# A change to a kernel

A Trainium2 kernel in raw Bass for eight cores. Each change is traced through the code before it is run; then its result is given, and at the end why.

## The inputs

From the reference program:

~~~python
kernel_name = 'mk_xattn_seq_d2_seqx_r4_d8e294'
~~~

The reference program's inputs, by name, type and shape, before any split over the cores:

~~~text
x: float32 [8, 256, 512]
ctx_2048: float32 [8, 256, 512]
L0_xattn_Wq: float32 [32, 256]
L0_xattn_bq: float32 [32]
L0_xattn_Wk: float32 [32, 256]
L0_xattn_bk: float32 [32]
L0_xattn_Wv: float32 [256, 256]
L0_xattn_bv: float32 [256]
L1_xattn_ln1_w: float32 [512]
L1_xattn_ln1_b: float32 [512]
L1_xattn_ln2_w: float32 [512]
L1_xattn_ln2_b: float32 [512]
L1_xattn_maa_x: float32 [512]
L1_xattn_maa_w1: float32 [512, 160]
L1_xattn_maa_w2: float32 [5, 32, 512]
L1_xattn_maa_stack: float32 [1, 5, 512]
L1_xattn_time_decay: float32 [512]
L1_xattn_td_w1: float32 [512, 64]
L1_xattn_td_w2: float32 [64, 512]
L1_xattn_u: float32 [32, 16, 1]
L1_xattn_Wr: float32 [512, 512]
L1_xattn_Wk: float32 [512, 512]
L1_xattn_Wv: float32 [512, 512]
L1_xattn_Wg: float32 [512, 512]
L1_xattn_Wo: float32 [512, 512]
L1_xattn_gn_w: float32 [512]
L1_xattn_gn_b: float32 [512]
L1_xattn_ffn_maa_k: float32 [512]
L1_xattn_ffn_maa_r: float32 [512]
L1_xattn_Wfk: float32 [512, 512]
L1_xattn_Wfr: float32 [512, 512]
L1_xattn_Wfv: float32 [512, 512]
~~~

## The kernel

This version passes the check below. Parts that the changes do not touch are left out, as marked.

~~~python
from contextlib import ExitStack
import concourse.bass as bass
from concourse import mybir
ALU = mybir.AluOpType
ACT = mybir.ActivationFunctionType
AX_X, AX_XY = mybir.AxisListType.X, mybir.AxisListType.XY
F32 = mybir.dt.float32
NCORES = 8
P = 128
TOK, E = 256, 512
NH = 2
T = TOK // NH
# ... lines 13 to 15 left out
SL = E // P
G = D // SL
DM, DD = 32, 64
NMIX = 5
MIX_K, MIX_W, MIX_V, MIX_R, MIX_G = range(NMIX)
# ... lines 21 to 34 left out
VECS = ["ln1_w", "ln1_b", "maa_x", "time_decay", "u", "gn_w", "gn_b", "ln2_w", "ln2_b", "ffn_k", "ffn_r"]
# ... lines 36 to 48 left out
AT = {use: i for i, use in enumerate(FRONT)}
FILLS = {"load": 12, "shift": 4, "h": 2}
_INS = ["wqk", "bqk", "ctx", "x", "wv", "consts", "heads", "state", "maa_w1", "maa_w2", "td_w1", "td_w2",
        "Wv", "Wk", "Wr", "Wg", "Wo", "Wfk", "Wfr", "Wfv"]
def xattn_rwkv_kernel(nc, io, out_dram):
    with ExitStack() as ctx:
        def sb(name, *shape):
            return ctx.enter_context(nc.sbuf_tensor(name, list(shape), F32))
        def sem(name):
            return ctx.enter_context(nc.semaphore(name))
# ... lines 59 to 72 left out
        w_proj = {n: sb(n, P, SL, SL, P) for n in ["Wr", "Wk", "Wv", "Wg", "Wfk"]}
# ... lines 74 to 76 left out
        vecs = {n: consts[:, VEC0 + i * SL:VEC0 + (i + 1) * SL] for i, n in enumerate(VECS)}
# ... lines 78 to 81 left out
        eps_col = sb("eps_col", P, 1)
        half_neg = sb("half_neg", P, 1)
# ... lines 84 to 92 left out
        x_res = sb("x_res", P, NH, E)
# ... lines 94 to 100 left out
        xx = xm[MIX_G]
# ... lines 102 to 114 left out
        ln2_stat, ln2_mv, ln2_var, ln2_rstd = sb("ln2_stat", P, NH, 6), sb("ln2_mv", P, NH, 2), sb("ln2_var", P, NH), sb("ln2_rstd", P, NH)
        ln2_neg_mean, ln2_shift = sb("ln2_neg_mean", P, 1), sb("ln2_shift", P, 1)
        xn2 = xn
        xc, sx2 = xa, sx
        xk2, xr2 = ctx_in[:, :, :].rearrange("p a (c t) -> p (a c) t", t=TOK), x_in[:, :, :].rearrange("p a (c t) -> p (a c) t", t=TOK)
# ... lines 120 to 126 stand in the diff
        decay_bank = (bank[5], bank[1])
        var_of, rstd_of = xcT_bank[:, 0:T], xcT_bank[:, T:2 * T]
        fr_bank, fv_bank = (bank[0], xcT_bank), (bank[5], bank[1])
        fk_bank = (bank[2], bank[7], bank[3], bank[4])
        shift_bank = wo_bank
# ... lines 132 to 147 left out
        w_landed = {n: sem(f"{n}_landed") for n in ["Wv", "Wk", "Wr", "Wg", "Wo", "Wfk", "Wfr", "Wfv"]}
# ... lines 149 to 154 left out
        scores_filled, max_ready, exp_ready, sum_inv_ready = sem("scores_filled"), sem("max_ready"), sem("exp_ready"), sem("sum_inv_ready")
        attn_ready, attnT_filled = sem("attn_ready"), sem("attnT_filled")
        attnT_ready = [sem(f"attnT{n}_ready") for n in range(NT)]
# ... lines 158 to 164 stand in the diff
        mixed = [sem(f"mixed{f}") for f in range(NMIX)]
        xm_ready = [sem(f"xm{f}_ready") for f in range(NMIX)]
        slot_filled, slot_mixed, xv_ready = sem("slot_filled"), sem("slot_mixed"), sem("xv_ready")
# ... lines 168 to 177 left out
        bonus_cross_ready, r_mod_ready = sem("bonus_cross_ready"), sem("r_mod_ready")
        sq_ready, var_filled, gstd_ready, grstd_ready = (sem(n) for n in ["sq_ready", "var_filled", "gstd_ready", "grstd_ready"])
        weighted, normed, gated, wo_filled, x1_ready = (sem(n) for n in ["weighted", "normed", "gated", "wo_filled", "x1_ready"])
# ... lines 181 to 187 stand in the diff
            "stat2_ready", "mv2_ready", "lvar2_ready", "lrstd2_ready", "xn2_ready"])
        fk1_filled = sem("fk1_filled")
        xcT_filled, xc_ready, sx2_ready, xk2_ready, xr2_ready = (sem(n) for n in ["xcT_filled", "xc_ready", "sx2_ready", "xk2_ready", "xr2_ready"])
# ... lines 191 to 197 left out
        def drained(h, use):
            if use == "k":
                return k_second_ready, KEYS_READY[h]
            if use == "v":
                return v_ready, SL + 1
            if h == 0 and use in ("v0", "v1", "v2", "v3"):
                return v_ready, int(use[1]) + 1
            if use == "m2":
                return (xm_ready[MIX_V], 1) if h > 0 else (slot_mixed, SL)
            if use == "td2" and h == 0:
                return rate_ready, 1
            if use == "td2s":
                return rate_ready, SL
            s, per = DRAINED[use]
            return s, (h + 1) * per
        def front_bank(h, use):
            return bank[FRONT_BANKS[h, use]]
        def filled(h, use):
            return AT[h, use] + 1
# ... lines 217 to 233 left out
        def _(sp):
# ... lines 235 to 253 left out
            load(w_proj["Wg"][:], io["Wg"], w_landed["Wg"])
# ... lines 255 to 262 left out
            for h in range(NH):
                for c, cols in enumerate(FV_COLS):
                    sp.wait_ge(out_ready, h * len(FV_COLS) + c + 1)
                    sp.dma_start(out_dram[toks(h), cols], x_res[:, h, cols]).then_inc(out_stored, 16)
# ... lines 267 to 270 left out
        def _(pe):
# ... lines 272 to 320 left out
            def claim(h, use):
                ps = FRONT_BANKS[h, use]
                before = [u for u in FRONT[:AT[h, use]] if FRONT_BANKS[u] == ps]
# ... lines 324 to 326 left out
            def front_xnT(h):
# ... lines 328 to 331 left out
                last.then_inc(front_filled, 1)
            def front_w1_first():
# ... lines 334 to 338 left out
                last.then_inc(front_filled, 1)
            def front_w1(h):
# ... lines 341 to 344 left out
                last.then_inc(front_filled, 1)
            def mix(h, *group):
                pe.wait_ge(ha_ready, h + 1)
                ps = [slots(claim(h, f"m{f}")) for f in group]
                for s in range(SL):
                    for f, of in zip(group, ps):
                        lo = f * DM % P
                        w2, hid = maa_w2a, h_a
                        early = (h, f) == (0, MIX_V) and s in VALUE_SLOT_BANK
                        into = bank[VALUE_SLOT_BANK[s]][:, 0:T] if early else of[:, s, :]
                        last = mm(into, w2[lo:lo + DM, s, :], hid[lo:lo + DM, toks(h)], start=True, stop=True)
                        if early:
                            last.then_inc(slot_filled, 1)
                        if s == SL - 1:
                            last.then_inc(front_filled, 1)
            def first_values():
                for s in range(SL):
                    pe.wait_ge(values_centred, s + 1)
                    pe.wait_ge(xv_ready, s + 1)
                    for o in range(SL):
                        ps = claim(0, f"v{o}") if s == 0 else front_bank(0, f"v{o}")
                        for slot, b in VALUE_SLOT_BANK.items():
                            if s == 0 and b == FRONT_BANKS[0, f"v{o}"]:
                                pe.wait_ge(slot_mixed, slot + 1)
# ... lines 369 to 375 stand in the diff
                x = xm[MIX_V] if (h, f) == (1, MIX_G) else xm[f]
# ... lines 377 to 384 stand in the diff
                for to in range(G):
                    last = mm(ps[H * to:H * (to + 1), :], ident[:, H * g:H * (g + 1)], v_sb[:, :, toks(0)], start=True, stop=True)
                last.then_inc(front_filled, 1)
            def td_hidden(h):
                pe.wait_ge(xm_ready[MIX_W], h + 1)
                ps = claim(h, "td1")
                mixing_input = xx if h == 0 else xx1
                for s in range(SL):
                    mm(ps[0:DD, 0:T], td_w1[:, s, :], xm[MIX_W][:, s, :], start=(s == 0), stop=(s == SL - 1))
                    last = mm(ps[DD:DD + DM, 0:T], maa_w1[:, s, P:NMIX * DM], mixing_input[:, s, :], start=(s == 0), stop=(s == SL - 1))
                last.then_inc(front_filled, 1)
            def first_decay():
                pe.wait_ge(tw_ready, 1)
                ps = slots(claim(0, "td2"))
                mm(ps[:, 0, :], td_w2[:, 0, :], tw[:, toks(0)], start=True, stop=True).then_inc(front_filled, 1)
            def decay_and_gate(h):
                pe.wait_ge(tw_ready, h + 1)
                use, slots_of = ("td2s", range(1, SL)) if h == 0 else ("td2", range(SL))
                ps, of_gate = slots(claim(h, use)), slots(claim(h, "m4"))
                for s in range(SL):
                    if s in slots_of:
                        decay = mm(ps[:, s, :], td_w2[:, s, :], tw[:, toks(h)], start=True, stop=True)
                        if s == SL - 1:
                            decay.then_inc(front_filled, 1)
                    last = mm(of_gate[:, s, :], maa_w2b[:, s, :], h_b[:, toks(h)], start=True, stop=True)
                last.then_inc(front_filled, 1)
            def wkv_bonus(h):
                pe.wait_ge(w_heads, 16)
                pe.wait_ge(v_ready, SL + 1)
                pe.wait_ge(bonus_cross_ready, h + 1)
                for s in range(SL):
                    last = mm(head_bank[:, 0:T + HT], head_sum, bonus[:, s, :], start=(s == 0), stop=(s == SL - 1))
                last.then_inc(bonus_filled, 1)
# ... lines 418 to 434 left out
            def head_variance(h):
                for s in range(SL):
                    pe.wait_ge(sq_ready, h * SL + s // PAIR * PAIR + PAIR)
                    last = mm(var_of, head_mean, sq[:, s, toks(h)], start=(s == 0), stop=(s == SL - 1))
                last.then_inc(var_filled, 1)
            def token_sum(ps, x, w, slots_of, first, last, cols=slice(0, E)):
                for s in slots_of:
                    done = mm(ps[:, cols], x[:, s], w[:, s, cols], start=(first and s == slots_of[0]), stop=(last and s == slots_of[-1]))
# ... lines 443 to 449 stand in the diff
            def back_bias(h, slots_of, cols=slice(0, E)):
                pe.wait_ge(w_landed["Wo"], 16)
                pe.wait_ge(gate_b_ready, SL)
                token_sum(wo_bank, gate_b[:, :, toks(h)], w_tok["Wo"], slots_of, False, False, cols)
            def back_wo(h):
                for s in range(SL):
                    pe.wait_ge(normed, SL + s + 1 if h > 0 else SL)
                    last = mm(wo_bank[:, :], yw[:, s, toks(h)], w_tok["Wo"][:, s, :], start=False, stop=(s == SL - 1))
                last.then_inc(wo_filled, 1)
            def back_xcT(h):
                pe.wait_ge(xn2_ready, h + 1)
                for s in range(SL):
                    last = nc.tensor.transpose(slots(xcT_bank)[:, s, :], xn2[:, h, s * P:(s + 1) * P], ident)
                last.then_inc(xcT_filled, 1)
            def back_shift(h):
                pe.wait_ge(shift_diff_ready, 1)
                pe.wait_ge(xn2_ready, h + 1)
                for s in range(SL):
                    last = mm(slots(shift_bank)[:, s, 1:T], xn2[:, h, s * P:(s + 1) * P], shift_diff[:, 1:T], start=True, stop=True)
                last.then_inc(shift_filled, 1)
            def back_fk(outs):
# ... lines 471 to 477 stand in the diff
                if outs[-1] == SL - 1:
                    last.then_inc(front_filled, 1)
            def back_fk_by_slot():
                for s in range(SL):
                    pe.wait_ge(xk2_ready, SL + s + 1)
                    for o in range(SL):
                        if s == 0 and o == 0:
                            pe.wait_ge(relu_ready, 1)
                        last = mm(fk_bank[o][:, 0:T], w_proj["Wfk"][:, s, o, :], xk2[:, s, toks(1)], start=(s == 0), stop=(s == SL - 1))
                        if s == SL - 1:
                            last.then_inc(fk1_filled, 1)
            def back_fr(h):
# ... lines 490 to 496 stand in the diff
                pe.wait_ge(w_landed["Wfv"], 16)
                pe.wait_ge(kk_ready, (h + 1) * SL)
# ... lines 499 to 522 left out
            mix(0, MIX_V, MIX_W, MIX_K, MIX_R)
# ... lines 524 to 527 left out
            project(0, "k0", "Wk", MIX_K, range(0, 1))
# ... lines 529 to 533 left out
            project(0, "k", "Wk", MIX_K, range(1, SL))
            front_w1(1)
            mix(1, MIX_V, MIX_K)
            project(0, "r", "Wr", MIX_R)
            project(1, "v", "Wv", MIX_V)
            mix(1, MIX_W, MIX_R)
            project(1, "k", "Wk", MIX_K)
            wkv_bonus(0)
# ... lines 542 to 544 left out
            wkv_bonus_out(0)
            project(0, "g", "Wg", MIX_G)
            wkv_reduce(0, 1)
# ... lines 548 to 559 stand in the diff
            back_shift(0)
# ... lines 561 to 569 stand in the diff
            back_fv(0, 0)
            back_xcT(1)
            back_fv(0, 1)
# ... lines 573 to 577 left out
        def _(dve):
            v = nc.vector
            def attention():
                dve.wait_ge(w_bqk, 16)
                dve.wait_ge(q_filled, 1)
                v.tensor_scalar(q_blocks, q_bank[:, 0:P], bqk[:, 0:1], None, ALU.add).then_inc(q_ready, 1)
# ... lines 584 to 602 left out
            def value_sums(s):
                if s == 0:
                    dve.wait_ge(w_landed["Wv"], 16)
                v.tensor_reduce(value_sum[:, s, :], w_proj["Wv"][:, s, :, :].rearrange("p o (g h) -> p h o g", h=H), AX_XY, ALU.add).then_inc(value_summed, 1)
            def first_state():
                dve.wait_ge(w_state, 16)
                of = state0.rearrange("p (s j) -> p s j", j=D)
                v.tensor_reduce(state_sum[:, :], of, AX_X, ALU.add).then_inc(state_summed, 1)
                dve.wait_ge(state_summed, 1)
                v.scalar_tensor_tensor(pairs[:, :, :, 0].rearrange("p (s c) r -> p s (c r)", s=SL), state_sum[:, :].unsqueeze(2).to_broadcast([P, SL, D]), -1.0 / D, of, ALU.mult, ALU.add)\
# ... lines 613 to 616 left out
            def invert(n):
                dve.wait_ge(exp_ready, n + 1)
                v.reciprocal(sum_inv[:, n:n + 1], row_sum[:, n:n + 1]).then_inc(sum_inv_ready, 1)
# ... lines 620 to 622 left out
            def attention_residual(h):
                dve.wait_ge(w_const, 16)
                dve.wait_ge(attn_filled, h + 1)
                v.scalar_tensor_tensor(x_res[:, h, :], out_bank[h][:, :], bv[:, h:h + 1], x_in[:, h, :], ALU.add, ALU.add).then_inc(x_mid_ready, 1)
            def normalise(dst, h, mean, inv_std, done):
                v.tensor_scalar(dst[:, h, :].rearrange("p (s g h) -> p h g s", s=SL, g=G), x_res[:, h, :].rearrange("p (h g s) -> p h g s", s=SL, g=G),
                                mean, inv_std, ALU.subtract, ALU.mult).then_inc(done, 1)
            def front_ln(h):
                dve.wait_ge(x_mid_ready, h + 1)
                v.bn_stats(ln_stat[:, h, :], x_res[:, h, :]).then_inc(stat_ready, 1)
# ... lines 633 to 637 left out
                v.tensor_scalar(ln_var[:, h:h + 1], ln_mv[:, h, 1:2], EPS, None, ALU.add).then_inc(lvar_ready, 1)
            def front_ln_apply(h):
                dve.wait_ge(first_std_ready, 1)
                v.reciprocal(ln_rstd[:, 0:1], ln_var[:, 0:1]).then_inc(lrstd_ready, 1)
                dve.wait_ge(lrstd_ready, h + 1)
                normalise(xn, h, ln_mv[:, h, 0:1], ln_rstd[:, h:h + 1], xn_ready)
            def front_tokens(h):
                dve.wait_ge(w_const, 16)
                dve.wait_ge(xa_prev_ready, 1)
                for s in range(SL):
                    now = xa[:, s, h * T + 1:(h + 1) * T + 1]
                    dve.wait_ge(xa_ready, s + 1)
                    v.tensor_tensor(sx[:, s, toks(h)], xa[:, s, h * T:(h + 1) * T], now, ALU.subtract).then_inc(sx_ready, 1)
                    dve.wait_ge(sx_ready, s + 1)
                    v.scalar_tensor_tensor(xx[:, s, :], sx[:, s, toks(h)], vecs["maa_x"][:, s:s + 1], now, ALU.mult, ALU.add).then_inc(xx_ready, 1)
            def mix(h, f):
                if h > 0:
                    dve.wait_ge(sx1_ready, SL)
                ps = slots(front_bank(h, f"m{f}"))
                dve.wait_ge(front_filled, filled(h, f"m{f}"))
                for s in range(SL):
                    v.scalar_tensor_tensor(ps[:, s, :], ps[:, s, :], maa_stack[:, f, s:s + 1], sx[:, s, toks(h)], ALU.add, ALU.mult).then_inc(mixed[f], 1)
                done = h + 1 if f != MIX_V else 1
                dve.wait_ge(mixed[f], done * SL)
                v.tensor_tensor(xm[f][:, :, :], ps, xa[:, :, h * T + 1:(h + 1) * T + 1], ALU.add).then_inc(xm_ready[f], 1)
            def mix_gate(h):
                if h > 0:
                    dve.wait_ge(sx1_ready, SL)
                    dve.wait_ge(front_filled, filled(1, "v"))
# ... lines 667 to 694 left out
            def first_key():
# ... lines 696 to 698 left out
                v.tensor_tensor(firsts(k_mod[:, some, toks(0)]), firsts(k_sb[:, some, toks(0)]), seconds(w_tok1[:, some, toks(0)]), ALU.mult).then_inc(k_first0_ready, 1)
            def decay_of_pairs(h):
                some = slice(1, SL) if h == 0 else slice(0, SL)
                dve.wait_ge(w_ready, 2 + h)
                v.tensor_tensor(pair_decay[:, h, some, 1:T1], firsts(w_tok1[:, some, toks(h)]), seconds(w_tok1[:, some, toks(h)]), ALU.mult).then_inc(pair_decay_ready, 1)
            def wkv_bonus(h):
                dve.wait_ge(k_ready, KEYS_READY[h])
                dve.wait_ge(front_filled, filled(h, "r"))
                if h > 0:
                    dve.wait_ge(bonus_filled, h)
                ps = slots(front_bank(h, "r"))
                dve.wait_ge(uk_ready, (h + 1) * SL)
                v.tensor_tensor(bonus[:, :, 0:T], ps, bonus[:, :, 0:T], ALU.mult).then_inc(bonus_ready, SL)
                v.tensor_tensor(bonus[:, :, T:T + HT], seconds(ps), firsts(k_sb[:, :, toks(h)]), ALU.mult).then_inc(bonus_cross_ready, 1)
            def wkv_receptance(h):
# ... lines 714 to 717 left out
                v.tensor_tensor(seconds(ps), seconds(ps), firsts(w_tok1[:, :, toks(h)]), ALU.mult).then_inc(r_mod_ready, 1)
            def wkv_bonus_v(h):
                dve.wait_ge(bonus_filled, h + 1)
                if h > 0:
                    dve.wait_ge(reduced, SL)
                dve.wait_ge(front_filled, filled(1, "td1"))
                c_row = head_bank[:, 0:T].unsqueeze(1).to_broadcast([P, SL, T])
                v.tensor_tensor(bonus_v[:, :, toks(h)], v_sb[:, :, toks(h)], c_row, ALU.mult).then_inc(bonus_v_ready, 1)
                c_row = head_bank[:, T:T + HT].unsqueeze(1).to_broadcast([P, SL, HT])
                v.tensor_tensor(bonus_v2[:, :, :], firsts(v_sb[:, :, toks(h)]), c_row, ALU.mult).then_inc(bonus_v_ready, 1)
            def first_products():
# ... lines 729 to 732 left out
                v.tensor_tensor(states[:, 0, 0:SL, :], vrep[:, 0, :, toks(0)], k_row, ALU.mult).then_inc(kv_ready, 1)
                dve.wait_ge(front_filled, filled(0, "spread1"))
                v.tensor_tensor(states[:, 0, SL:2 * SL, :], slots(front_bank(0, "spread1")), k_row, ALU.mult).then_inc(kv_ready, 1)
            def wkv_add(h, c):
                dve.wait_ge(kv_ready, GP)
                v.tensor_tensor(*add_operands(h, c), ALU.add).then_inc(added, 1)
            def wkv_scan(h, c):
                n = h * SL + c // (G // GP)
                dve.wait_ge(row0_ready, 1 + h * (c // 2 + 1))
                if h * NCH + c < DVE_KV:
                    dve.wait_ge(added, c + 1)
                else:
                    dve.wait_ge(pool_added, h * NCH + c + 1 - DVE_KV)
                if n == 0:
                    dve.wait_ge(first_decay_ready, 1)
                else:
                    dve.wait_ge(decay_ready, n)
                w = decay_rows(n).rearrange("p a t -> p (a t)")
                for lo in range(0, CROWS, SROWS):
                    st = pairs[:, c, lo:lo + SROWS, :].rearrange("p a t -> p (a t)")
                    v.tensor_tensor_scan(st, w, st, 0.0, ALU.mult, ALU.add).then_inc(scanned, 1)
            def wkv_prod(h, c, n=1):
                s = c // (G // GP)
                dve.wait_ge(r_mod_ready, h + 1)
                dve.wait_ge(scanned, GP * (h * NCH + c + n))
                r_row = slots(front_bank(h, "r"))[:, s, :].rearrange("p (m e) -> p m e", e=2).unsqueeze(1).to_broadcast([P, n * CROWS, HT, 2])
                freed = h * NCH + c + n - 1 - NS
                if freed >= 0:
                    dve.wait_ge(reduced, freed // (G // GP) + 1)
                st = pairs[:, c:c + n, :, 0:HT].rearrange("p b r m -> p (b r) m").unsqueeze(3).to_broadcast([P, n * CROWS, HT, 2])
                out = states[:, buf(h, c):buf(h, c) + n, :, :].rearrange("p b r (m e) -> p (b r) m e", e=2)
                v.tensor_tensor(out, st, r_row, ALU.mult).then_inc(prod_ready, n)
            def back_weight(h):
# ... lines 766 to 768 left out
                v.tensor_tensor(yw[:, :, toks(h)], slots(reduce_bank), gate_w[:, :, toks(h)], ALU.mult).then_inc(weighted, 1)
            def back_scale(h):
                dve.wait_ge(gstd_ready, h + 1)
                if h == 0:
                    v.reciprocal(rstd[:, toks(0)], rstd[:, toks(0)]).then_inc(grstd_ready, 1)
                    dve.wait_ge(grstd_ready, 1)
                    r_row = rstd[:, toks(0)].unsqueeze(1).to_broadcast([P, SL, T])
                    v.tensor_tensor(yw[:, :, toks(0)], slots(reduce_bank), r_row, ALU.mult).then_inc(scaled, 1)
                    return
                v.reciprocal(rstd_of, rstd[:, toks(h)]).then_inc(grstd_ready, 1)
                dve.wait_ge(grstd_ready, h + 1)
                dve.wait_ge(weighted, 1)
                dve.wait_ge(gate_b_ready, SL)
                for s in range(SL):
                    scale = v.tensor_tensor(yw[:, s, toks(h)], yw[:, s, toks(h)], rstd_of, ALU.mult)
                    if s == 0:
                        scale.then_inc(normed, 1)
                        continue
                    scale.then_inc(slot_scaled, 1)
                    dve.wait_ge(slot_scaled, s)
                    v.tensor_tensor(yw[:, s, toks(h)], yw[:, s, toks(h)], gate_b[:, s, toks(h)], ALU.add).then_inc(normed, 1)
            def back_gate():
                dve.wait_ge(gate_ready, 1)
                dve.wait_ge(affine_ready, SL)
                v.tensor_tensor(yw[:, :, toks(0)], slots(reduce_bank), gate[:, :, toks(0)], ALU.mult).then_inc(normed, SL)
            def back_ln(h):
                dve.wait_ge(wo_filled, h + 1)
# ... lines 796 to 803 stand in the diff
                normalise(xn2, h, ln2_mv[:, h, 0:1], ln2_rstd[:, h:h + 1], xn2_ready)
            def back_keys(h):
                for s in range(SL):
                    now, n = xc[:, s, h * T + 1:(h + 1) * T + 1], s + 1
                    dve.wait_ge(xc_ready, 1 + h * SL + n)
                    v.tensor_tensor(sx2[:, s, toks(h)], xc[:, s, h * T:(h + 1) * T], now, ALU.subtract).then_inc(sx2_ready, 1)
                    dve.wait_ge(sx2_ready, n)
                    v.scalar_tensor_tensor(xk2[:, s, toks(h)], sx2[:, s, toks(h)], vecs["ffn_k"][:, s:s + 1], now, ALU.mult, ALU.add).then_inc(xk2_ready, 1)
            def back_first_keys():
                dve.wait_ge(shift_filled, 1)
                dve.wait_ge(ffn_vecs_ready, 2)
                dve.wait_ge(xc_ready, 1 + SL)
                for s in range(SL):
                    v.scalar_tensor_tensor(xk2[:, s, 1:T], slots(shift_bank)[:, s, 1:T], ffn_vecs[:, 0, s:s + 1], xc[:, s, 2:T + 1], ALU.mult, ALU.add).then_inc(xk2_ready, 1)
            def back_receptance(h):
                now = xc[:, :, h * T + 1:(h + 1) * T + 1]
                dve.wait_ge(sx2_ready, SL)
                for s in range(SL):
                    v.scalar_tensor_tensor(xr2[:, s, toks(h)], sx2[:, s, toks(h)], vecs["ffn_r"][:, s:s + 1], now[:, s, :], ALU.mult, ALU.add).then_inc(xr2_ready, 1)
            def back_out(h):
                dve.wait_ge(th_ffn_ready, h + 1)
                for c, cols in enumerate(FV_COLS):
                    n = h * len(FV_COLS) + c + 1
                    dve.wait_ge(fv_filled, n)
                    v.scalar_tensor_tensor(th_ffn[:, h, cols], th_ffn[:, h, cols], 1.0, fv_bank[c][:, 0:cols.stop - cols.start], ALU.add, ALU.mult).then_inc(gated_ffn, 1)
                    dve.wait_ge(gated_ffn, n)
                    v.scalar_tensor_tensor(x_res[:, h, cols], th_ffn[:, h, cols], 0.5, x_res[:, h, cols], ALU.mult, ALU.add).then_inc(out_ready, 1)
            v.memset(ones[:, :], 1.0).then_inc(consts_set, 1)
            v.memset(eps_col[:, :], EPS).then_inc(consts_set, 1)
            v.memset(half_neg[:, :], -0.5).then_inc(consts_set, 1)
# ... lines 834 to 845 left out
            mix(0, MIX_W)
            mix(0, MIX_K)
            mix(0, MIX_R)
# ... lines 849 to 851 left out
            wkv_add(0, 0)
            wkv_scan(0, 0)
# ... lines 854 to 873 stand in the diff
            wkv_scan(0, 6)
            wkv_scan(0, 7)
            wkv_prod(0, 6, 2)
# ... lines 877 to 890 stand in the diff
            wkv_scan(1, 5)
            wkv_prod(1, 4, 2)
            wkv_scan(1, 6)
            wkv_prod(1, 6)
            wkv_scan(1, 7)
            wkv_prod(1, 7)
            back_weight(1)
            back_scale(1)
# ... lines 899 to 905 left out
        def _(act):
            a = nc.scalar.activation
            def attention_inputs():
                act.wait_ge(consts_set, CONSTS_SET)
                a(wait_col[:, :], half_neg[:, :], ACT.Exp)
                act.wait_ge(w_bqk, 16)
                act.wait_ge(k_filled, 1)
                a(k_rep, k_bank[:, :], ACT.Identity, bias=bqk[:, 1:2]).then_inc(k_ready_a, 1)
            def attention_exp(n):
                act.wait_ge(max_ready, n + 1)
                a(exp_n[:, n, :], score_bank[n][:, :], ACT.Exp, bias=neg_max[:, n:n + 1], accum_out=row_sum[:, n:n + 1]).then_inc(exp_ready, 1)
            def value_copy(c):
                act.wait_ge(v0_filled, 2 * c + 2)
                a(vT[:, 2 * c:2 * c + 2, :].rearrange("p m c -> p (m c)"), value_bank[c][:, :], ACT.Copy).then_inc(vT_ready, 1)
            def attn_copy(n):
                act.wait_ge(attnT_filled, n + 1)
                a(exp_T[:, n, :], attnT_bank[n][:, :], ACT.Copy).then_inc(attnT_ready[n], 1)
            def value_means(q):
                act.wait_ge(value_summed, PAIR * (q + 1))
                some = slice(PAIR * q, PAIR * (q + 1))
                a(value_mean[:, some, :], value_sum[:, some, :], ACT.Copy, scale=1.0 / D).then_inc(value_mean_ready, 1)
            def front_prev():
                act.wait_ge(w_state, 16)
                a(xa[:, :, 0], prev_att, ACT.Copy).then_inc(xa_prev_ready, 1)
            def first_std():
                act.wait_ge(mv_ready, 1)
                a(ln_var[:, 0:1], ln_mv[:, 0, 1:2], ACT.Sqrt, bias=eps_col[:, 0:1]).then_inc(first_std_ready, 1)
            def front_xa(h):
                act.wait_ge(front_filled, filled(h, "xnT"))
                ps = slots(front_bank(h, "xnT"))
                for s in range(SL):
                    a(xa[:, s, h * T + 1:(h + 1) * T + 1], ps[:, s, :], ACT.Identity, bias=vecs["ln1_b"][:, s:s + 1], scale=vecs["ln1_w"][:, s:s + 1]).then_inc(xa_ready, 1)
            def front_apply():
                act.wait_ge(mv_ready, NH)
                a(ln2_neg_mean[:, :], ln_mv[:, 1, 0:1], ACT.Copy, scale=-1.0).then_inc(neg_mean_ready, 1)
                act.wait_ge(neg_mean_ready, 1)
                act.wait_ge(lrstd_ready, NH)
                a(ln2_shift[:, :], ln2_neg_mean[:, :], ACT.Copy, scale=ln_rstd[:, 1:2]).then_inc(mean_scaled, 1)
                act.wait_ge(mean_scaled, 1)
                a(xn[:, 1, :].rearrange("p (s g h) -> p h g s", s=SL, g=G), x_res[:, 1, :].rearrange("p (h g s) -> p h g s", s=SL, g=G),
                  ACT.Identity, bias=ln2_shift[:, 0:1], scale=ln_rstd[:, 1:2]).then_inc(xn_ready, 1)
            def front_h(h):
                act.wait_ge(front_filled, filled(h, "w1"))
                ps = front_bank(h, "w1")
                a(h_a[:, toks(h)], ps[:, 0:T], ACT.Tanh).then_inc(ha_ready, 1)
            def td_hidden(h):
                act.wait_ge(front_filled, filled(h, "td1"))
                a(low_act[0:DD + DM, toks(h)], front_bank(h, "td1")[0:DD + DM, 0:T], ACT.Tanh).then_inc(tw_ready, 1)
            def td_rate(h, s):
                act.wait_ge(front_filled, filled(h, "td2s" if h == 0 and s > 0 else "td2"))
                if h > 0:
                    act.wait_ge(w_ready, 2)
                a(rate[:, s, :], slots(front_bank(h, "td2"))[:, s, :], ACT.Exp, bias=vecs["time_decay"][:, s:s + 1]).then_inc(rate_ready, 1)
            def td_token(h, some):
                act.wait_ge(rate_ready, h * SL + some.stop)
                a(w_tok1[:, some, toks(h)], rate[:, some, :], ACT.Exp, scale=-1.0).then_inc(w_ready, 1)
            def td_decay(h, s):
# ... lines 963 to 968 left out
                a(decay_rows(n), pair_decay[:, h, s, :].unsqueeze(1).to_broadcast([P, SROWS, T1]), ACT.Copy).then_inc(decay_ready, 1)
            def evacuate(h, use, dst, ready):
                act.wait_ge(front_filled, filled(h, use))
                a(dst[:, :, toks(h)], slots(front_bank(h, use)), ACT.Copy).then_inc(ready, 1)
            def spread(g):
                act.wait_ge(front_filled, filled(0, f"spread{g}"))
                if g == 1:
                    act.wait_ge(kv_ready, GP)
                a(vrep[:, g, :, toks(0)], slots(front_bank(0, f"spread{g}")), ACT.Copy).then_inc(spread_ready, 1)
            def first_values():
                for o in range(SL):
                    act.wait_ge(front_filled, filled(0, f"v{o}"))
                    a(v_sb[:, o, toks(0)], front_bank(0, f"v{o}")[:, 0:T], ACT.Copy).then_inc(v_ready, 1)
            def keys(h, use, some):
                act.wait_ge(front_filled, filled(h, use))
                ps = slots(front_bank(h, use))[:, some, :]
                a(k_sb[:, some, toks(h)], ps, ACT.Copy).then_inc(k_ready, 1)
                a(seconds(k_mod[:, some, toks(h)]), seconds(ps), ACT.Copy).then_inc(k_second_ready, 1)
            def front_gate(h):
                act.wait_ge(front_filled, filled(h, "g"))
                a(gate[:, :, toks(h)], slots(front_bank(h, "g")), ACT.Silu).then_inc(gate_ready, 1)
            def gate_affine(h):
                act.wait_ge(gate_ready, h + 1)
                act.wait_ge(front_filled, filled(1, "w1"))
                for s in range(SL):
                    a(gate_w[:, s, toks(h)], gate[:, s, toks(h)], ACT.Copy, scale=vecs["gn_w"][:, s:s + 1]).then_inc(gate_w_ready, 1)
                act.wait_ge(gate_w_ready, SL)
                for s in range(SL):
                    a(gate_b[:, s, toks(h)], gate[:, s, toks(h)], ACT.Copy, scale=vecs["gn_b"][:, s:s + 1]).then_inc(gate_b_ready, 1)
            def back_x1(h):
                act.wait_ge(stat2_ready, h + 1)
                a(x_res[:, h, :], wo_bank[:, :], ACT.Copy).then_inc(x1_ready, 1)
# ... lines 1001 to 1004 left out
            def bring_sqrt():
                a(wait_col[:, :], eps_col[:, :], ACT.Sqrt)
            def back_affine():
                act.wait_ge(scaled, 1)
                for s in range(SL):
                    a(slots(reduce_bank)[:, s, :], yw[:, s, toks(0)], ACT.Identity, bias=vecs["gn_b"][:, s:s + 1], scale=vecs["gn_w"][:, s:s + 1]).then_inc(affine_ready, 1)
            def back_gstd(h):
                act.wait_ge(var_filled, h + 1)
                a(rstd[:, toks(h)], var_of, ACT.Sqrt, bias=eps_col[:, 0:1]).then_inc(gstd_ready, 1)
            def bonus_keys(h, some):
                act.wait_ge(k_ready, KEYS_READY[h] if some.stop == SL else 1)
                if h > 0:
                    act.wait_ge(bonus_filled, h)
                for s in range(some.start, some.stop):
# ... lines 1019 to 1024 stand in the diff
                a(ln2_shift[:, :], ln2_neg_mean[:, :], ACT.Copy, scale=ln2_rstd[:, h:h + 1]).then_inc(mean2_scaled, 1)
# ... lines 1026 to 1031 stand in the diff
                    a(xr2[:, s, 1:T], slots(shift_bank)[:, s, 1:T], ACT.Copy, scale=ffn_vecs[:, 1, s:s + 1]).then_inc(xr2_scaled, 1)
            def back_xc(h):
                act.wait_ge(xcT_filled, h + 1)
                if h == 0:
                    a(xc[:, :, 0], prev_ffn, ACT.Copy).then_inc(xc_ready, 1)
                for s in range(SL):
                    a(xc[:, s, h * T + 1:(h + 1) * T + 1], slots(xcT_bank)[:, s, :], ACT.Identity, bias=vecs["ln2_b"][:, s:s + 1], scale=vecs["ln2_w"][:, s:s + 1])\
                        .then_inc(xc_ready, 1)
            def back_kk(h):
                if h == 0:
                    act.wait_ge(front_filled, filled(h, "fk"))
# ... lines 1043 to 1051 left out
            def back_th(h):
                act.wait_ge(fr_filled, h + 1)
                act.wait_ge(weighted, 1)
                a(th_ffn[:, h, :], fr_bank[h][:, :], ACT.Tanh, scale=0.5).then_inc(th_ffn_ready, 1)
# ... lines 1056 to 1066 left out
            bring_sqrt()
# ... lines 1068 to 1100 left out
            bring_sqrt()
            back_square(0)
            back_gstd(0)
            back_affine()
# ... lines 1105 to 1117 stand in the diff
            back_x1(1)
            back_xc(1)
            back_kk(1)
            back_th(1)
# ... lines 1122 to 1130 stand in the diff
            def centre_values(s):
                pool.wait_ge(value_mean_ready, s // PAIR + 1)
                of = w_proj["Wv"][:, s, :, :].rearrange("p o (g h) -> p (o g) h", h=H)
                g_.tensor_tensor(of, of, value_mean[:, s, :].unsqueeze(1).to_broadcast([P, SL * G, H]), ALU.subtract).then_inc(values_centred, 1)
            def row0(c):
                pool.wait_ge(prod_ready, c + 2)
                g_.tensor_copy(pairs[:, c:c + 2, :, 0], pairs[:, c:c + 2, :, HT]).then_inc(row0_ready, 1)
            def keys(h):
# ... lines 1139 to 1141 left out
                g_.tensor_tensor(firsts(k_mod[:, some, toks(h)]), firsts(k_sb[:, some, toks(h)]), seconds(w_tok1[:, some, toks(h)]), ALU.mult).then_inc(k_first_ready, 1)
            def products(h, c):
# ... lines 1144 to 1157 left out
                g_.tensor_tensor(*kv_operands(h, c), ALU.mult).then_inc(pool_kv_ready, 1)
            def add(h, c):
                pool.wait_ge(pool_kv_ready, h * NCH + c + 1 - DVE_KV)
                if h > 0:
                    pool.wait_ge(row0_ready, 1 + c // 2 + 1)
                g_.tensor_tensor(*add_operands(h, c), ALU.add).then_inc(pool_added, 1)
# ... lines 1164 to 1178 stand in the diff
            def front_shift():
                for s in range(SL):
                    pool.wait_ge(xa_ready, SL + s + 1)
                    g_.tensor_tensor(sx[:, s, toks(1)], xa[:, s, T:2 * T], xa[:, s, T + 1:2 * T + 1], ALU.subtract).then_inc(sx1_ready, 1)
            pool.wait_ge(consts_set, CONSTS_SET)
            for n in range(NT):
                pool.wait_ge(sum_inv_ready, n + 1)
                g_.tensor_scalar(exp_n[:, n, :], exp_n[:, n, :], sum_inv[:, n:n + 1], 1.0, ALU.mult, ALU.mult).then_inc(attn_ready, 1)
# ... lines 1187 to 1192 left out
            g_.tensor_tensor(shift_diff[:, 1:T], ident[:, 0:T - 1], ident[:, 1:T], ALU.subtract).then_inc(shift_diff_ready, 1)
# ... lines 1194 to 1198 left out
            add(0, 1)
            for c in range(3, NCH):
                products(0, c)
                add(0, c - 1)
            keys(1)
            products(1, 0)
            add(0, NCH - 1)
            row0(0)
            for c in range(1, 6):
                products(1, c)
                add(1, c - 1)
# ... lines 1210 to 1223 stand in the diff
    from concourse import mybir as _mybir
    from concourse.bass_utils import run_bass_kernel_spmd as run
# ... lines 1226 to 1238 left out
    column = {n: channels(t(pre1 + {"ffn_k": "ffn_maa_k", "ffn_r": "ffn_maa_r"}.get(n, n)).reshape(E), 0) for n in VECS}
    stack = channels(t(pre1 + "maa_stack").reshape(NMIX, E), 1).transpose(1, 0, 2).reshape(P, NMIX * SL)
    arrays = {
# ... lines 1242 to 1247 left out
        "maa_w2": channels(np.concatenate([t(pre1 + "maa_w2").reshape(NMIX * DM, E), t(pre1 + "maa_stack").reshape(NMIX, E)[MIX_G:]], axis=0), 1).transpose(0, 2, 1),
# ... lines 1249 to 1253 left out
    for n in ["Wr", "Wk", "Wv", "Wg", "Wfk"]:
# ... lines 1255 to 1258 left out
    for core in range(NCORES):
# ... lines 1260 to 1269 left out
~~~

## The check

Each version is built for the chip and then run in the instruction-level simulator with its race detector on. The run must end, and the outputs must be finite and agree with the reference within bounds. A version can fail by a data race, a semaphore race, a deadlock, NaN or inf, wrong values, a read of memory that it has not written, or a refusal by the build. The simulator fills memory that was never written with NaN and refuses most reads of bytes that still belong to an earlier tile.

## Change 1, to the kernel above

~~~diff
--- before.py
+++ after.py
@@ -120,7 +120,7 @@
         shift_diff = sb("shift_diff", P, T)
         value_sum, value_mean = shift_diff[:, 0:SL * H].rearrange("p (s h) -> p s h", h=H), wv[:, 1, 0:SL * H].rearrange("p (s h) -> p s h", h=H)
         state_sum = sb("state_sum", P, SL)
-        ffn_vecs, ffn_first = sb("ffn_vecs", P, 2, SL), sb("ffn_first", P, 3, SL)
+        ffn_vecs, ffn_first = sb("ffn_vecs", P, 2, SL), sb("ffn_first", P, SL)
         kk = [inv_diag[:, :, :], exp_sum[:, :].rearrange("p (s t) -> p s t", t=T)]
         bank = [ctx.enter_context(nc.psum_tensor(f"bank{i}", [P, 512], F32)) for i in range(8)]
         reduce_bank, head_bank, wo_bank, xcT_bank, fill_bank = bank[3], bank[4], bank[7], bank[6], bank[7]
@@ -158,7 +158,7 @@
         attn_filled, x_mid_ready = sem("attn_filled"), sem("x_mid_ready")
         front_filled = sem("front_filled")
         stat_ready, mv_ready, lvar_ready, lrstd_ready, xn_ready = (sem(n) for n in ["stat_ready", "mv_ready", "lvar_ready", "lrstd_ready", "xn_ready"])
-        first_std_ready, neg_mean_ready, mean_scaled = sem("first_std_ready"), sem("neg_mean_ready"), sem("mean_scaled")
+        first_std_ready, neg_mean_ready, mean_scaled, first_std2_ready = (sem(n) for n in ["first_std_ready", "neg_mean_ready", "mean_scaled", "first_std2_ready"])
         xa_prev_ready = sem("xa_prev_ready")
         xa_ready, sx_ready, sx1_ready, xx1_ready = (sem(n) for n in ["xa_ready", "sx_ready", "sx1_ready", "xx1_ready"])
         xx_ready, ha_ready = sem("xx_ready"), sem("ha_ready")
@@ -181,7 +181,7 @@
         gate_b_ready, slot_scaled, affine_ready = sem("gate_b_ready"), sem("slot_scaled"), sem("affine_ready")
         value_summed, value_mean_ready, values_centred, state_summed = sem("value_summed"), sem("value_mean_ready"), sem("values_centred"), sem("state_summed")
         xr2_scaled = sem("xr2_scaled")
-        scaled, ffn_vecs_ready, first_scaled, first_added = sem("scaled"), sem("ffn_vecs_ready"), sem("first_scaled"), sem("first_added")
+        scaled, ffn_vecs_ready, first_added = sem("scaled"), sem("ffn_vecs_ready"), sem("first_added")
         shift_diff_ready, shift_filled, sx2_first_ready = sem("shift_diff_ready"), sem("shift_filled"), sem("sx2_first_ready")
         neg_mean2_ready, mean2_scaled = sem("neg_mean2_ready"), sem("mean2_scaled")
         stat2_ready, mv2_ready, lvar2_ready, lrstd2_ready, xn2_ready = (sem(n) for n in [
@@ -369,7 +369,7 @@
                         last = mm(ps[:, 0:T], w_proj["Wv"][:, s, o, :], xm[MIX_V][:, s, :], start=(s == 0), stop=(s == SL - 1))
                         if s == SL - 1:
                             last.then_inc(front_filled, 1)
-            def project(h, use, name, f, outs=range(SL), last_part=True):
+            def project(h, use, name, f, outs=range(SL)):
                 pe.wait_ge(w_landed[name], 16)
                 pe.wait_ge(xm_ready[f], h + 1 if f != MIX_V else 1)
                 ps = slots(claim(h, use))
@@ -377,8 +377,7 @@
                 for o in outs:
                     for s in range(SL):
                         last = mm(ps[:, o, :], w_proj[name][:, s, o, :], x[:, s, :], start=(s == 0), stop=(s == SL - 1))
-                if last_part:
-                    last.then_inc(front_filled, 1)
+                last.then_inc(front_filled, 1)
             def spread(g):
                 pe.wait_ge(v_ready, SL)
                 ps = claim(0, f"spread{g}")
@@ -443,7 +442,8 @@
                 return done
             def back_residual(h):
                 if h > 0:
-                    pe.wait_ge(xr2_ready, h * SL)
+                    pe.wait_ge(xk2_ready, SL)
+                    pe.wait_ge(xr2_scaled, SL)
                 pe.wait_ge(gate_ready, 1)
                 pe.wait_ge(x_mid_ready, h + 1)
                 mm(wo_bank[:, :], ident, x_res[:, h, :], start=True, stop=False)
@@ -471,7 +471,7 @@
                 pe.wait_ge(w_landed["Wfk"], 16)
                 ps = slots(claim(0, "fk"))
                 pe.wait_ge(xk2_ready, SL)
-                pe.wait_ge(first_added, 1)
+                pe.wait_ge(first_added, SL)
                 for o in outs:
                     for s in range(SL):
                         last = mm(ps[:, o, :], w_proj["Wfk"][:, s, o, :], xk2[:, s, toks(0)], start=(s == 0), stop=(s == SL - 1))
@@ -490,7 +490,7 @@
                 pe.wait_ge(w_landed["Wfr"], 16)
                 if h == 0:
                     pe.wait_ge(relu_ready, 1)
-                    pe.wait_ge(first_added, 2)
+                    pe.wait_ge(first_added, 2 * SL)
                 pe.wait_ge(xr2_ready, (h + 1) * SL)
                 token_sum(fr_bank[h], xr2[:, :, toks(h)], w_tok["Wfr"], range(SL), True, True).then_inc(fr_filled, 1)
             def back_fv(h, c, slots_of=range(SL)):
@@ -548,12 +548,11 @@
             project(1, "r", "Wr", MIX_R)
             wkv_reduce(0, 2)
             wkv_reduce(0, 3)
+            wkv_bonus(1)
+            head_variance(0)
             back_residual(0)
-            project(1, "g", "Wg", MIX_G, range(0, 1), last_part=False)
-            head_variance(0)
-            project(1, "g", "Wg", MIX_G, range(1, SL))
+            project(1, "g", "Wg", MIX_G)
             back_wo(0)
-            wkv_bonus(1)
             wkv_reduce(1, 0)
             wkv_bonus_out(1)
             back_xcT(0)
@@ -561,9 +560,9 @@
             wkv_reduce(1, 1)
             back_fk(range(0, SL))
             wkv_reduce(1, 2)
+            back_residual(1)
             back_fr(0)
             wkv_reduce(1, 3)
-            back_residual(1)
             head_variance(1)
             back_bias(1, range(0, 1))
             back_wo(1)
@@ -796,8 +795,13 @@
                 v.bn_stats(ln2_stat[:, h, :], wo_bank[:, :]).then_inc(stat2_ready, 1)
                 dve.wait_ge(stat2_ready, h + 1)
                 v.bn_aggr(ln2_mv[:, h, :], ln2_stat[:, h, :]).then_inc(mv2_ready, 1)
+                if h == 0:
+                    return
                 dve.wait_ge(mv2_ready, h + 1)
                 v.tensor_scalar(ln2_var[:, h:h + 1], ln2_mv[:, h, 1:2], EPS, None, ALU.add).then_inc(lvar2_ready, 1)
+            def back_first_rstd():
+                dve.wait_ge(first_std2_ready, 1)
+                v.reciprocal(ln2_rstd[:, 0:1], ln2_var[:, 0:1]).then_inc(lrstd2_ready, 1)
             def back_ln_apply(h):
                 dve.wait_ge(lrstd2_ready, h + 1)
                 dve.wait_ge(x1_ready, h + 1)
@@ -854,20 +858,20 @@
             second_input()
             mix_gate(0)
             decay_of_pairs(0)
-            wkv_scan(0, 1)
             mix(1, MIX_V)
             mix(1, MIX_K)
+            wkv_scan(0, 1)
             wkv_bonus(0)
             wkv_receptance(0)
+            wkv_prod(0, 0, 2)
+            mix(1, MIX_W)
             wkv_scan(0, 2)
+            mix(1, MIX_R)
             wkv_scan(0, 3)
-            mix(1, MIX_W)
-            wkv_prod(0, 0, 2)
-            mix(1, MIX_R)
             wkv_bonus_v(0)
             wkv_prod(0, 2, 2)
+            wkv_scan(0, 4)
             mix_gate(1)
-            wkv_scan(0, 4)
             wkv_scan(0, 5)
             wkv_prod(0, 4, 2)
             decay_of_pairs(1)
@@ -877,14 +881,15 @@
             wkv_bonus(1)
             wkv_receptance(1)
             wkv_scan(1, 0)
+            wkv_bonus_v(1)
+            back_scale(0)
             wkv_scan(1, 1)
-            back_scale(0)
+            back_gate()
             wkv_prod(1, 0, 2)
-            back_gate()
             wkv_scan(1, 2)
             back_ln(0)
+            back_first_rstd()
             wkv_scan(1, 3)
-            wkv_bonus_v(1)
             wkv_prod(1, 2, 2)
             wkv_scan(1, 4)
             back_first_keys()
@@ -1019,6 +1024,7 @@
                     a(bonus[:, s, 0:T], k_sb[:, s, toks(h)], ACT.Copy, scale=vecs["u"][:, s:s + 1]).then_inc(uk_ready, 1)
             def back_apply(h):
                 act.wait_ge(mv2_ready, h + 1)
+                a(ln2_var[:, 0:1], ln2_mv[:, h, 1:2], ACT.Sqrt, bias=eps_col[:, 0:1]).then_inc(first_std2_ready, 1)
                 a(ln2_neg_mean[:, :], ln2_mv[:, h, 0:1], ACT.Copy, scale=-1.0).then_inc(neg_mean2_ready, 1)
                 act.wait_ge(neg_mean2_ready, 1)
                 act.wait_ge(lrstd2_ready, h + 1)
@@ -1026,6 +1032,15 @@
                 act.wait_ge(mean2_scaled, 1)
                 a(xn2[:, h, :].rearrange("p (s g h) -> p h g s", s=SL, g=G), wo_bank[:, :].rearrange("p (h g s) -> p h g s", s=SL, g=G),
                   ACT.Identity, bias=ln2_shift[:, 0:1], scale=ln2_rstd[:, h:h + 1]).then_inc(xn2_ready, 1)
+                a(x_res[:, h, :], wo_bank[:, :], ACT.Copy).then_inc(x1_ready, 1)
+            def back_first_token(x, name):
+                if name == "ffn_k":
+                    act.wait_ge(xc_ready, 1 + SL)
+                    for s in range(SL):
+                        a(ffn_first[:, s:s + 1], xc[:, s, 1:2], ACT.Identity, bias=xc[:, s, 0:1], scale=-1.0).then_inc(sx2_first_ready, 1)
+                    act.wait_ge(sx2_first_ready, SL)
+                for s in range(SL):
+                    a(x[:, s, 0:1], ffn_first[:, s:s + 1], ACT.Identity, bias=xc[:, s, 1:2], scale=vecs[name][:, s:s + 1]).then_inc(first_added, 1)
             def back_scale_shift():
                 act.wait_ge(xk2_ready, SL)
                 for s in range(SL):
@@ -1105,13 +1120,14 @@
             td_decay(1, 2)
             front_gate(1)
             gate_affine(1)
-            back_x1(0)
+            bring_sqrt()
             back_apply(0)
             td_decay(1, 3)
             back_xc(0)
+            back_first_token(xk2, "ffn_k")
             back_scale_shift()
+            back_first_token(xr2, "ffn_r")
             back_kk(0)
-            bring_sqrt()
             back_square(1)
             back_gstd(1)
             back_th(0)
@@ -1122,9 +1138,9 @@
         @block.gpsimd
         def _(pool):
             g_ = nc.gpsimd
-            def ln_power(h, var, rstd_col, lvar_s, lrstd_s):
-                pool.wait_ge(lvar_s, h + 1)
-                g_.tensor_tensor(rstd_col[:, h:h + 1], var[:, h:h + 1], half_neg[:, 0:1], ALU.pow).then_inc(lrstd_s, 1)
+            def second_power():
+                pool.wait_ge(lvar2_ready, 1)
+                g_.tensor_tensor(ln2_rstd[:, 1:2], ln2_var[:, 1:2], half_neg[:, 0:1], ALU.pow).then_inc(lrstd2_ready, 1)
             def first_power():
                 pool.wait_ge(lvar_ready, 1)
                 g_.tensor_tensor(ln_rstd[:, 1:2], ln_var[:, 1:2], half_neg[:, 0:1], ALU.pow).then_inc(lrstd_ready, 1)
@@ -1164,15 +1180,6 @@
             def ffn_scales():
                 for i, n in enumerate(["ffn_k", "ffn_r"]):
                     g_.tensor_tensor(ffn_vecs[:, i, :], vecs[n], vecs["ln2_w"], ALU.mult).then_inc(ffn_vecs_ready, 1)
-            def first_token():
-                pool.wait_ge(xc_ready, 1 + SL)
-                g_.tensor_tensor(ffn_first[:, 0, :], xc[:, :, 0], xc[:, :, 1], ALU.subtract).then_inc(sx2_first_ready, 1)
-                pool.wait_ge(sx2_first_ready, 1)
-                for i, n in enumerate(["ffn_k", "ffn_r"]):
-                    g_.tensor_tensor(ffn_first[:, 1 + i, :], ffn_first[:, 0, :], vecs[n], ALU.mult).then_inc(first_scaled, 1)
-                pool.wait_ge(first_scaled, 2)
-                for i, x in enumerate([xk2, xr2]):
-                    g_.tensor_tensor(x[:, :, 0], ffn_first[:, 1 + i, :], xc[:, :, 1], ALU.add).then_inc(first_added, 1)
             def receptance_add():
                 pool.wait_ge(xr2_scaled, SL)
                 g_.tensor_tensor(xr2[:, :, 1:T], xr2[:, :, 1:T], xc[:, :, 2:T + 1], ALU.add).then_inc(xr2_ready, SL)
@@ -1210,14 +1217,12 @@
                 if c % 2 == 1:
                     row0(c + 1)
             add(1, 5)
-            ln_power(0, ln2_var, ln2_rstd, lvar2_ready, lrstd2_ready)
             products(1, 6)
             products(1, 7)
             add(1, 6)
-            first_token()
             add(1, 7)
             receptance_add()
-            ln_power(1, ln2_var, ln2_rstd, lvar2_ready, lrstd2_ready)
+            second_power()
 def kernel(**inputs):
     import numpy as np
     import concourse.bacc as bacc
~~~

### Trace

Step 1. Inventory, in the diff's order.
- `ffn_first` shrinks from `[P, 3, SL]` to `[P, SL]`.
- Semaphore `first_std2_ready` is added; `first_scaled` goes.
- `project` loses `last_part`, so every call increments `front_filled`.
- `back_residual(1)` waits on `xk2_ready` SL and `xr2_scaled` SL instead of `xr2_ready` SL.
- `back_fk` waits for `first_added` SL, `back_fr` for 2*SL.
- PE order: `wkv_bonus(1)` and `head_variance(0)` go before `back_residual(0)`, the g projection is whole, and `back_residual(1)` goes before `back_fr(0)`.
- DVE: `back_ln(0)` stops after `bn_aggr`, `back_first_rstd` is new, and scans, mixes, products, `wkv_bonus_v(1)` and `back_gate` move.
- ACT: `back_apply` gains a Sqrt and, at its end, the copy `wo_bank` to `x_res`. `back_first_token` is new, `back_x1(0)` goes, and `bring_sqrt` moves up.
- Pool: `first_token` and `ln_power` go; `second_power` is new.

Step 2. `ffn_first` and the first token. SL = 4. ACT waits `xc_ready` 1 + 4 = 5, which `back_xc(0)` supplies (one for column 0, four slots). For s = 0, 1, 3 it writes `ffn_first[:, s:s+1]` = -1 * xc[:, s, 1] + xc[:, s, 0], the difference the Pool version formed. After `sx2_first_ready` 4 it writes x[:, s, 0] = first * vec + xc[:, s, 1]. Bias and scale are [P, 1] SBUF operands, which ACTIVATE takes. Counts: the ffn_k call brings `first_added` to 4, the ffn_r call to 8; the waits are 4 and 8. They match.

Step 3. `front_filled`. The old g projection gave one increment, on its second part; the new single call gives one. Its position after `project(1, "r", ...)` is kept, so `filled(1, "g")` still names it. No other call in the diff passed `last_part=False`.

Step 4. `wkv_bonus(1)` earlier. It writes `head_bank` (bank 4) after `bonus_cross_ready` 2. DVE raises that in `wkv_bonus(1)`, which stands after `wkv_bonus_v(0)`, the reader of the old row, and VectorE is a strict FIFO. Could it deadlock? DVE's `wkv_bonus(1)` needs `k_ready`, `filled(1, "r")`, `bonus_filled` 1 and `uk_ready`; the second and third come from earlier PE work, and `k_ready` and `uk_ready` from ACT. The place of ACT's `bonus_keys(1)` call is left out, but the function printed has no wait on the g projection. DVE `wkv_bonus_v(1)` then waits `bonus_filled` 2, which PE gives before `head_variance(0)`, and `reduced` SL, from earlier `wkv_reduce(0, ...)` calls. `back_scale(0)` behind it needs `gstd_ready` 1, fed by `head_variance(0)`, which has no wait on `bonus_v`. No cycle appears.

Step 5. `back_gate` before `wkv_prod(1, 0, 2)`. It waits `gate_ready` 1 and `affine_ready` 4. ACT `back_affine` waits `scaled` 1 from `back_scale(0)`, just ahead on DVE with only a scan between. It reads `reduce_bank`; PE's `wkv_reduce(1, 0)` follows `back_wo(0)`, which waits `normed` SL, raised by `back_gate`. Ordered.

Step 6. The front DVE moves. `wkv_prod(0, 0, 2)` waits `scanned` GP * 2; scans 0 and 1 are both issued before it, and `wkv_receptance(0)` too. The claims behind `mix(1, ...)` rest on left-out tables; nothing printed there shows a wait on scan 1, 2 or 3.

Step 7. The second LN for h = 0. DVE: `bn_stats`, `bn_aggr`, `mv2_ready` 1, return. ACT: Sqrt of the variance with EPS as bias into `ln2_var[:, 0:1]`, `first_std2_ready` 1. DVE: reciprocal, `lrstd2_ready` 1. ACT then waits `lrstd2_ready` 1. The two engines alternate without a cycle. For h = 1, `lvar2_ready` is raised once, `second_power` waits for 1, and `lrstd2_ready` becomes 2 for `back_ln_apply(1)`. Consistent.

Step 8. `back_residual(1)` overwrites `wo_bank`, bank 7. Last contents: the shift result, since `shift_bank = wo_bank`. Its readers are `back_first_keys` (DVE, `xk2_ready` to 4) and `back_scale_shift` (ACT, `xr2_scaled` to 4). The new waits name both readers directly, so the earlier position is covered.

Step 9. Bank 7 one stage earlier: who still reads `wo_bank` when the shift is written? Old ACT order: `back_x1(0)` copies `wo_bank` into `x_res`, then `back_apply(0)` reads `wo_bank` and raises `xn2_ready`. ACT is a strict FIFO, so `xn2_ready` 1 meant both reads were over. New order at the end of `back_apply`:
`a(xn2[:, h, :]..., wo_bank[:, :]...).then_inc(xn2_ready, 1)`
`a(x_res[:, h, :], wo_bank[:, :], ACT.Copy).then_inc(x1_ready, 1)`
The copy now reads the whole bank, 512 fp32 on 128 partitions, after `xn2_ready` is raised.

Step 10. Does PE wait for that copy? PE runs `back_xcT(0)`, then `back_shift(0)`. `back_xcT` waits `xn2_ready` 1 and makes four transposes into bank 6. `back_shift` waits `shift_diff_ready` 1 and `xn2_ready` 1, then writes `slots(shift_bank)[:, s, 1:T]` for s = 0..3 with `start=True`, columns 1..127, 129..255 and so on of bank 7. Neither waits on `x1_ready`. The printed wait on it is in DVE's `back_ln_apply`, which is used for the second half. An indirect order would need an ACT increment from the copy or after it; ACT's later increments, such as `xc_ready`, are awaited only by PE work after the shift or by other engines, none of which signals PE before the shift after such a wait. The Pool's `shift_diff_ready` comes from far earlier in the kernel. So nothing orders the ACT read and the PE writes.

Step 11. Size of the window. By the Trainium skill's "ScalarE: Activation LUTs", an ACTIVATE of 512 elements costs at least 186 + 427 ns, roughly 610 ns. Four transposes and the first shift matmul can begin inside that time. The Trainium skill's "PSUM — Partial Sum Buffer" also makes TensorE write against ScalarE read on one bank and quadrant a collision, so even column 0 gives no shelter. If a write lands first, `x_res[:, 0, :]` gets shift values, but the unordered access comes before any value comparison.

Step 12. Weighing. Counts, the first-token arithmetic, the LN hand-off and the `back_residual(1)` waits hold on what is printed. The fault is the `x_res` copy placed behind `xn2_ready` while `back_shift(0)` overwrites the same bank on that signal alone. It exists on every schedule as an unordered pair, ahead of any wrong output. The forecast is a data race on bank 7 between ACT's copy and PE's shift matmuls.

Verdict before the run: it fails with a data race (chance of passing: 4 in 100).

### Result

The version failed with a data race.

~~~text
PsumBankConflict: PSUM bank conflict (core 0): PE WRITE(bank7) and the earlier Activation READ(bank7) both use PSUM bank 7, partitions 0-31, and nothing orders them: the earlier instruction is Activation instruction #93 and engine PE is only synchronized with Activation instructions through #92.
Prior Instruction I-1327 : ACT Activation out=[dt.float32@x_res_set:[[1024, 128], [1, 512]]] in=[dt.float32@bank7_set:[[512, 128], [1, 512]], 0, 1, 0] func=ActivationFunctionType.Copy  update:S[x1_ready]++1
Current Instruction I-596 :  PE Matmult wait:S[xn2_ready]>=1 out=[dt.float32@bank7_set+1:[[512, 128], [1, 127]]] in=[dt.float32@shift_diff_set+1:[[128, 128], [1, 127]], dt.float32@xn_set:[[1024, 128], [1, 128]]] start_tensor_calc=True stop_tensor_calc=True tile_size=(128, 128) tile_position=(0, 0) 
~~~

## Trying a fix

Steps 9 and 10 found this fault. Activation #93 (I-1327) is the copy that raises `x1_ready`; PE's I-596 in `back_shift(0)` knows only #92, through `xn2_ready`. PE must wait for `x1_ready` there, which keeps the copy behind the normalisation.

~~~diff
--- before.py
+++ after.py
@@ -464,4 +464,5 @@
             def back_shift(h):
                 pe.wait_ge(shift_diff_ready, 1)
+                pe.wait_ge(x1_ready, h + 1)
                 pe.wait_ge(xn2_ready, h + 1)
                 for s in range(SL):
~~~

`back_apply(0)` issues the copy with no further wait, so count 1 arrives without PE's shift and no cycle forms. The second `x1_ready` increment follows `stat2_ready` 2, hence PE's later `wo_filled`, so it is ordered after the new wait. `back_residual(1)` names both shift readers. The remaining risk is a fault in later work that this one hid, such as a claim in left-out lines; it weighs little. Chance of passing: 85 in 100.

The patched version passed the check.

The run confirms that the added `x1_ready` wait closes the race and brings no deadlock or other failure in the simulator; the patched version was not run on a chip. The patch cures the fault and keeps the whole change. It gives up only the overlap of the copy with `back_shift(0)`; the transposes of `back_xcT(0)` may still run beside it. Setting the copy ahead of the `xn2` activation in `back_apply` would also put it before the rise of `xn2_ready`; that was not run.

## Why change 1 failed

The rule, from the Trainium skill's PSUM page, is that two engines must not touch one bank and quadrant at the same time. A signal raised before the last read of a bank does not free that bank for another engine. Before the change, `back_x1(0)` stood ahead of `back_apply(0)`, so the copy was over when `xn2_ready` rose. By that page an overlap on a chip raises `PSUM_COLLISION` and the read mostly returns wrong data; that overlap was not run.

The trace in hindsight. The forecast of a data race was right, and steps 9 and 10 decided it. Step 2 misread one line: it lists s = 0, 1, 3, while `for s in range(SL)` with SL = 4 also covers s = 2. Its count of 4 for `sx2_first_ready` is right only with all four slots. Step 11's figures recount: 512 × 0.833 is about 427, plus 186 gives about 613 ns; that PE starts within that window is an estimate, not run. Step 4 leaned on the unprinted place of `bonus_keys(1)`, and step 6 on left-out claim tables. The patched version keeps the lines of steps 2 to 8, so in the simulator those doubts are settled; nothing about the chip is.

To carry over. When a read of a PSUM bank is moved behind the instruction whose semaphore frees that bank, check every later access to that bank and quadrant by another engine: it must be ordered after the last read, through that read's increment or a completion signal that follows it (an increment on a bare trailing nop is none). An earlier increment on the same queue is not enough.
